# A change to a kernel

A Trainium2 kernel in Tile for eight cores. Each change is traced through the code before it is run; then its result is given, and at the end why.

## The inputs

From the reference program:

~~~python
kernel_name = 'mk_flamingo_gated_d1_seqx_r4_4de3cc'
~~~

The reference program's inputs, by name, type and shape, before any split over the cores:

~~~text
x: bfloat16 [16, 256, 512]
ctx_2048: bfloat16 [16, 256, 512]
g_xattn: bfloat16 [1]
g_ffn: bfloat16 [1]
L0_xattn_Wh: bfloat16 [4, 128, 128]
L0_xattn_wg_w: bfloat16 [512, 512]
L0_xattn_wo_w: bfloat16 [512, 512]
L0_xattn_gn_gamma: bfloat16 [512]
L0_xattn_gn_beta: bfloat16 [512]
L0_ffn_gate_w: bfloat16 [8, 512]
L0_ffn_expert_gate: bfloat16 [8, 352, 512]
L0_ffn_expert_up: bfloat16 [8, 352, 512]
L0_ffn_expert_down: bfloat16 [8, 512, 352]
L0_ffn_shared_gate: bfloat16 [704, 512]
L0_ffn_shared_up: bfloat16 [704, 512]
L0_ffn_shared_down: bfloat16 [512, 704]
~~~

## The kernel

This version passes the check below.

~~~python
import numpy as np
import concourse.bass as bass
from concourse import mybir
F32 = mybir.dt.float32
BF = mybir.dt.bfloat16
ACT = mybir.ActivationFunctionType
OP = mybir.AluOpType
AX = ("core_a", "core_b", "hbm")
X = mybir.AxisListType.X
GROUPS = [list(range(8))]
C = 112
ET = mybir.EngineType
def input_shard_spec():
    return {"x": (None, AX, None)}
def _decay_table():
    H, S = 4, 256
    gam = 1.0 - 2.0 ** (-5.0 - np.arange(H, dtype=np.float64))
    idx = np.arange(S, dtype=np.float64)
    expo = idx[None, :] - idx[:, None]
    D = np.where(expo[None] <= 0, gam[:, None, None] ** np.minimum(expo, 0)[None], 0.0)
    D = D / np.sqrt(D.sum(axis=-1))[:, None, :] / np.sqrt(128.0)
    t = D.reshape(H, 8, 32, 2, 128).transpose(1, 4, 0, 3, 2)
    return np.ascontiguousarray(t.reshape(8, 128, H * 2 * 32)).astype(np.float32)
def _consts():
    c = np.zeros((128, 128 * 3 + C), np.float32)
    c[:, 0:128] = np.eye(128)
    c[:, 128:256] = np.triu(np.ones((128, 128)), 1)
    c[:, 256:384] = 1.0
    c[:, 384:] = np.arange(C)[None, :]
    return c
def kernel(tc, ins, outs):
    nc = tc.nc
    out = outs[0]
    x = ins["x"].rearrange("b s d -> (b s) d")
    ctx = ins["ctx_2048"].rearrange("b s d -> (b s) d")
    eg = ins["L0_ffn_expert_gate"].rearrange("e i h -> (e i) h")
    eu = ins["L0_ffn_expert_up"].rearrange("e i h -> (e i) h")
    ed = ins["L0_ffn_expert_down"].rearrange("e h i -> (e h) i")
    table = nc.inline_tensor(_decay_table(), name="decay_table")
    consts_d = nc.inline_tensor(_consts(), name="small_consts")
    pid = nc.gpsimd.partition_id()
    with tc.sbuf_pool(name="cst", bufs=1) as cst, tc.sbuf_pool(name="wts", bufs=1) as wts, \
            tc.sbuf_pool(name="pha", bufs=1) as pa, tc.psum_pool(name="ps", bufs=2) as ps:
        cons = cst.tile([128, 384 + C], BF, name="cons")
        ident, tri, ones, iota = cons[:, 0:128], cons[:, 128:256], cons[:, 256:384], cons[:, 384:384 + C]
        g2b = cst.tile([128, 2], BF, name="g2b")
        tg = cst.tile([128, 2], F32, name="tg")
        gnv = cst.tile([8, 128], BF, name="gnv")
        gb = cst.tile([128, 8], F32, name="gb")
        gamf, betf = gb[:, 0:4], gb[:, 4:8]
        ones512 = cst.tile([128, 128], BF, name="ones512")
        nc.vector.memset(ones512[:], 1.0 / 512)
        mhalf = cst.tile([128, 4], F32, name="mhalf")
        gw = cst.tile([8, 512], BF, name="gw")
        gwT = cst.tile([128, 4, 8], BF, name="gwT")
        x1 = cst.tile([128, 4, 512], F32, name="x1")
        hT = cst.tile([128, 4, 512], BF, name="hT")
        wgT_p = [wts.tile([128, 4, 704], BF, name=f"wge{e}") for e in range(4)]
        wuT_p = [wts.tile([128, 4, 704], BF, name=f"wue{e}") for e in range(4)]
        wdT_p = [wts.tile([128, 3, 1024], BF, name=f"wde{e}") for e in range(4)]
        wgT_e = [wgT_p[e // 2][:, :, (e % 2) * 352:(e % 2 + 1) * 352] for e in range(8)]
        wuT_e = [wuT_p[e // 2][:, :, (e % 2) * 352:(e % 2 + 1) * 352] for e in range(8)]
        wdT_e = [wdT_p[e // 2][:, :, (e % 2) * 512:(e % 2 + 1) * 512] for e in range(8)]
        wgT_s = wts.tile([128, 4, 704], BF, name="wgs")
        wuT_s = wts.tile([128, 4, 704], BF, name="wus")
        wdT_s = wts.tile([128, 6, 512], BF, name="wds")
        def mi(dt=F32, shape=(128, 512)):
            return ps.tile(list(shape), dt, name="mi", tag="mi", bufs=2)
        xs = pa.tile([128, 4, 512], BF, name="xs")
        Wh = pa.tile([128, 4, 128], BF, name="Wh")
        wg = pa.tile([128, 4, 512], BF, name="wg", tag="wg")
        wo = pa.tile([128, 4, 512], BF, name="wo")
        mask = pa.tile([128, 256], F32, name="mask")
        V = pa.tile([128, 32, 512], BF, name="V", tag="V")
        pct_cm = tc.sbuf_pool(name="pct", bufs=1)
        pct = pct_cm.__enter__()
        pieces = [2, 4, 4, 4, 2]
        cT, owner = [], []
        for i, n in enumerate(pieces):
            t = pct.tile([128, 4, n * 256], BF, name=f"cT{i}")
            cT.append(t)
            owner += [(t, k * 256) for k in range(n)]
        def load_ct(i):
            r0 = sum(pieces[:i]) * 256
            nc.sync.dma_start_transpose(out=cT[i][:], in_=ctx[r0:r0 + pieces[i] * 256, :])
        nc.sync.dma_start(out=xs[:, 0:2, :], in_=x[0:256, :].rearrange("(j p) d -> p j d", p=128))
        nc.sync.dma_start(out=xs[:, 2:4, :], in_=x[256:512, :].rearrange("(j p) d -> p j d", p=128))
        nc.gpsimd.dma_start(out=cons[:], in_=consts_d[:, :])
        nc.sync.dma_start(out=Wh[:], in_=ins["L0_xattn_Wh"].rearrange("h d e -> d h e"))
        load_ct(0)
        nc.gpsimd.dma_start(out=mask[:], in_=table[bass.ds(pid, 1), :, :].rearrange("o p f -> (o p) f"))
        load_ct(1)
        load_ct(2)
        nc.sync.dma_start(out=wg[:], in_=ins["L0_xattn_wg_w"].rearrange("(k p) j -> p k j", p=128))
        load_ct(3)
        load_ct(4)
        nc.sync.dma_start(out=wo[:], in_=ins["L0_xattn_wo_w"].rearrange("(k p) j -> p k j", p=128))
        nc.sync.dma_start_transpose(out=wgT_s[:], in_=ins["L0_ffn_shared_gate"][:, :])
        nc.sync.dma_start_transpose(out=wuT_s[:], in_=ins["L0_ffn_shared_up"][:, :])
        nc.sync.dma_start_transpose(out=wdT_s[:, 0:5, :], in_=ins["L0_ffn_shared_down"][:, 0:640])
        nc.sync.dma_start_transpose(out=wdT_s[:, 5:6, :], in_=ins["L0_ffn_shared_down"][:, 576:704])
        for e in range(4):
            nc.sync.dma_start_transpose(out=wgT_p[e][:], in_=eg[e * 704:(e + 1) * 704, :])
            nc.sync.dma_start_transpose(out=wuT_p[e][:], in_=eu[e * 704:(e + 1) * 704, :])
            nc.sync.dma_start_transpose(out=wdT_p[e][:, 0:2, :], in_=ed[e * 1024:(e + 1) * 1024, 0:256])
            nc.sync.dma_start_transpose(out=wdT_p[e][:, 2:3, :], in_=ed[e * 1024:(e + 1) * 1024, 224:352])
        sched = tc.manual_schedule(engines={ET.PE, ET.DVE, ET.Activation, ET.Pool})
        sched.__enter__()
        warm = cst.tile([128, 1], F32, name="warm")
        nc.vector.memset(warm[:], 0.0)
        nc.scalar.activation(warm[:], warm[:], ACT.Silu)
        nc.scalar.dma_start(out=gnv[0:4, :], in_=ins["L0_xattn_gn_gamma"].rearrange("(k p) -> k p", p=128))
        nc.scalar.dma_start(out=gnv[4:8, :], in_=ins["L0_xattn_gn_beta"].rearrange("(k p) -> k p", p=128))
        nc.scalar.dma_start(out=gw[:], in_=ins["L0_ffn_gate_w"][:, :])
        nc.scalar.dma_start(out=g2b[:, 0:1], in_=ins["g_xattn"].rearrange("(o n) -> o n", o=1).to_broadcast([128, 1]))
        nc.scalar.dma_start(out=g2b[:, 1:2], in_=ins["g_ffn"].rearrange("(o n) -> o n", o=1).to_broadcast([128, 1]))
        nc.vector.memset(mhalf[:], -0.5)
        nc.vector.memset(ones512[:], 1.0 / 512)
        AT = pa.tile([128, 8, 32], BF, name="AT")
        sc = ps.tile([128, 8, 32], F32, name="sc", tag="y", bufs=1)
        def scores(b):
            t, bo = owner[b]
            for h in range(4):
                for tt in range(2):
                    nc.tensor.matmul(sc[:, h * 2 + tt, :], lhsT=t[:, h, bo + tt * 128: bo + tt * 128 + 128],
                                     rhs=qT[:, h, b * 32:(b + 1) * 32], start=(b == 0 and h == 0 and tt == 0), stop=(b == 15),
                                     skip_group_check=True)
        def values(b, act=False):
            t, bo = owner[b]
            for tt in range(2):
                vp = ps.tile([128, 512], F32, name="vp", tag="vg", bufs=3)
                for h in range(4):
                    nc.tensor.matmul(vp[:, h * 128:(h + 1) * 128], lhsT=t[:, h, bo + tt * 128: bo + tt * 128 + 128],
                                     rhs=Wh[:, h, :], start=True, stop=True)
                (nc.vector.tensor_copy if tt and not act else nc.scalar.copy)(V[:, b * 2 + tt, :], vp[:])
        xl = pa.tile([128, 4, 512], BF, name="xl", tag="xlw")
        xlT = pa.tile([128, 4, 512], BF, name="xlT", tag="xlT")
        st = pa.tile([128, 4, 6], F32, name="st")
        mv = pa.tile([128, 4, 2], F32, name="mv")
        rs = pa.tile([128, 4], F32, name="rs")
        whT = pa.tile([128, 4, 128], BF, name="whT")
        Mh = pa.tile([128, 4, 128], BF, name="Mh")
        qT = pa.tile([128, 4, 512], BF, name="qT", tag="qT")
        tp = mi(BF)
        for h in range(4):
            nc.tensor.transpose(tp[:, h * 128:(h + 1) * 128], Wh[:, h, :], ident)
        nc.scalar.copy(whT[:].rearrange("p h e -> p (h e)"), tp[:])
        mp = mi()
        for h in range(4):
            nc.tensor.matmul(mp[:, h * 128:(h + 1) * 128], lhsT=whT[:, h, :], rhs=whT[:, h, :], start=True, stop=True)
        nc.scalar.copy(Mh[:].rearrange("p h e -> p (h e)"), mp[:])
        for j in range(4):
            nc.vector.bn_stats(st[:, j, :], xs[:, j, :])
            nc.vector.bn_aggr(mv[:, j, :], st[:, j, :])
            if j % 2:
                js = slice(j - 1, j + 1)
                nc.vector.tensor_scalar(rs[:, js], mv[:, js, 1], 1e-5, None, OP.add)
                nc.gpsimd.tensor_tensor(rs[:, js], rs[:, js], mhalf[:, js], OP.pow)
        for j in range(4):
            nc.vector.tensor_scalar(xl[:, j, :], xs[:, j, :], mv[:, j, 0:1], rs[:, j:j + 1], OP.subtract, OP.mult)
        values(0)
        for h in range(4):
            tp = mi(BF)
            for j in range(4):
                nc.tensor.transpose(tp[:, j * 128:(j + 1) * 128], xl[:, j, h * 128:(h + 1) * 128], ident)
            (nc.vector.tensor_copy if h % 2 else nc.scalar.copy)(xlT[:, h, :], tp[:])
        values(1)
        for h in range(4):
            qp = mi()
            nc.tensor.matmul(qp[:], lhsT=Mh[:, h, :], rhs=xlT[:, h, :], start=True, stop=True)
            (nc.vector.tensor_copy if h % 2 else nc.scalar.copy)(qT[:, h, :], qp[:])
        for b in range(2, 10):
            values(b)
            scores(b - 2)
        nc.scalar.activation(tg[:], g2b[:], ACT.Tanh)
        scores(8)
        scores(9)
        tp = mi(BF, (128, 40))
        nc.tensor.transpose(tp[:, 0:8], gnv[:], cons[0:8, 0:8])
        for k in range(4):
            nc.tensor.transpose(tp[:, 8 + k * 8:16 + k * 8], gw[:, k * 128:(k + 1) * 128], cons[0:8, 0:8])
        nc.vector.tensor_copy(gb[:], tp[:, 0:8])
        nc.vector.tensor_copy(gwT[:].rearrange("p k e -> p (k e)"), tp[:, 8:40])
        wT = pa.tile([128, 4, 512], BF, name="wT", tag="xlw")
        bW = pa.tile([128, 4, 512], BF, name="bW")
        def gate_w(j):
            wp = mi()
            for k in range(4):
                nc.tensor.matmul(wp[:], lhsT=wg[:, k, j * 128:(j + 1) * 128], rhs=xlT[:, k, :], start=(k == 0), stop=(k == 3))
            nc.scalar.activation(wT[:, j, :], wp[:], ACT.Relu)
            nc.vector.tensor_scalar(bW[:, j, :], wT[:, j, :], betf[:, j:j + 1], None, OP.mult)
            nc.vector.tensor_scalar(wT[:, j, :], wT[:, j, :], gamf[:, j:j + 1], None, OP.mult)
        for j in range(4):
            gate_w(j)
        for b in range(10, 14):
            scores(b)
        values(10)
        values(11)
        scores(14)
        scores(15)
        am = pa.tile([128, 256], F32, name="am")
        nc.vector.tensor_tensor(am[:], sc[:].rearrange("p a s -> p (a s)"), mask[:], OP.mult)
        nc.vector.scalar_tensor_tensor(am[:], am[:], -1.0, am[:], OP.mult, OP.max)
        nc.vector.tensor_scalar(AT[:].rearrange("p a s -> p (a s)"), am[:], 1.0, None, OP.max)
        values(12, True)
        values(13, True)
        base = x1
        def base_of(j):
            bp = mi()
            for k in range(4):
                nc.tensor.matmul(bp[:], lhsT=bW[:, k, j * 128:(j + 1) * 128], rhs=wo[:, k, :], start=(k == 0), stop=(k == 3))
            nc.vector.scalar_tensor_tensor(base[:, j, :], bp[:], tg[:, 0:1], xs[:, j, :], OP.mult, OP.add)
        oso = [pa.tile([128, 2, 4, 256], BF, name="oso", tag="xlT"), pa.tile([128, 2, 4, 256], BF, name="oso1")]
        def attend(hf):
            Os = oso[hf][:, 0, :, :]
            for hp in range(2):
                oT = ps.tile([128, 2, 256], F32, name="oT", tag="oa", bufs=2)
                for hi in range(2):
                    h = hp * 2 + hi
                    for b in range(8):
                        for tt in range(2):
                            nc.tensor.matmul(oT[:, hi, b * 32:(b + 1) * 32], lhsT=V[:, (hf * 8 + b) * 2 + tt, h * 128:(h + 1) * 128],
                                             rhs=AT[:, h * 2 + tt, :], start=(tt == 0), stop=(tt == 1))
                (nc.vector.tensor_copy if hp and not hf else nc.scalar.copy)(Os[:, hp * 2:hp * 2 + 2, :], oT[:])
        attend(0)
        base_of(0)
        values(14, True)
        values(15, True)
        pct_cm.__exit__(None, None, None)
        with tc.sbuf_pool(name="pm", bufs=1) as pm:
            hh = pa.tile([128, 4, 512], BF, name="hh", tag="qT")
            G2 = pa.tile([128, 2, 4, 256], BF, name="G2", tag="wg")
            gst = [pm.tile([128, 3, 2], F32, name="gst", bufs=2) for _ in range(2)]
            rs2 = [pm.tile([128, 2], F32, name="rs2", bufs=2) for _ in range(2)]
            st2 = [pm.tile([128, 2, 6], F32, name="st2", bufs=2) for _ in range(2)]
            mv2 = [pm.tile([128, 2, 2], F32, name="mv2", bufs=2) for _ in range(2)]
            def center(hf):
                cs = slice(hf * 256, hf * 256 + 256)
                G, Os, Oq = G2[:, hf, :, :], oso[hf][:, 0, :, :], oso[hf][:, 1, :, :]
                mu = mi(F32, (128, 256))
                for h in range(4):
                    nc.tensor.matmul(mu[:], lhsT=ones512[:], rhs=Os[:, h, :], start=(h == 0), stop=(h == 3))
                for hp in range(2):
                    hs = slice(hp * 2, hp * 2 + 2)
                    nc.vector.tensor_tensor(Os[:, hs, :], Os[:, hs, :], mu[:].rearrange("p (o t) -> p o t", o=1).to_broadcast([128, 2, 256]), OP.subtract)
                    nc.scalar.activation(Oq[:, hs, :], Os[:, hs, :], ACT.Square, scale=1.0 / 64.0)
                for hp in range(2):
                    hs = slice(hp * 2, hp * 2 + 2)
                    nc.vector.tensor_tensor(G[:, hs, :], Os[:, hs, :], wT[:, hs, cs], OP.mult)
            def stats(hf):
                Oq = oso[hf][:, 1, :, :]
                sp = mi(F32, (128, 2))
                for j in range(2):
                    for h in range(4):
                        nc.tensor.matmul(sp[:, j:j + 1], lhsT=Oq[:, h, j * 128:(j + 1) * 128], rhs=ones[:, 0:1],
                                         start=(h == 0), stop=(h == 3))
                g = gst[hf]
                nc.vector.tensor_scalar(g[:, 0, :], sp[:], 4096.0 / 512, 1e-3, OP.mult, OP.add)
                nc.gpsimd.tensor_tensor(g[:, 1, :], g[:, 0, :], mhalf[:, 0:2], OP.pow)
            def project_mm(hf):
                p1s = []
                for j in range(2):
                    p1 = mi() if hf else ps.tile([128, 512], F32, name="p1", tag="vg", bufs=3)
                    for k in range(4):
                        nc.tensor.matmul(p1[:], lhsT=G2[:, hf, k, j * 128:(j + 1) * 128], rhs=wo[:, k, :], start=(k == 0), stop=(k == 3))
                    p1s.append(p1)
                return p1s
            def project_x1(hf, p1s):
                j0 = hf * 2
                nc.vector.tensor_scalar(gst[hf][:, 2, :], gst[hf][:, 1, :], tg[:, 0:1], None, OP.mult)
                for j in range(2):
                    nc.vector.scalar_tensor_tensor(x1[:, j0 + j, :], p1s[j][:], gst[hf][:, 2, j:j + 1], base[:, j0 + j, :], OP.mult, OP.add)
                    nc.vector.bn_stats(st2[hf][:, j, :], x1[:, j0 + j, :])
                    nc.vector.bn_aggr(mv2[hf][:, j, :], st2[hf][:, j, :])
                nc.vector.tensor_scalar(rs2[hf][:], mv2[hf][:, :, 1], 1e-5, None, OP.add)
                nc.gpsimd.tensor_tensor(rs2[hf][:], rs2[hf][:], mhalf[:, 0:2], OP.pow)
            def norm2(hf):
                j0 = hf * 2
                nb = pm.tile([128, 1], F32, name="nb", bufs=2)
                nc.vector.scalar_tensor_tensor(nb[:], mv2[hf][:, 1, 0:1], -1.0, rs2[hf][:, 1:2], OP.mult, OP.mult)
                nc.vector.tensor_scalar(hh[:, j0, :], x1[:, j0, :], mv2[hf][:, 0, 0:1], rs2[hf][:, 0:1], OP.subtract, OP.mult)
                nc.scalar.activation(hh[:, j0 + 1, :], x1[:, j0 + 1, :], ACT.Identity, scale=rs2[hf][:, 1:2], bias=nb[:])
            def transpose_hh(hf):
                j0 = hf * 2
                for j in range(2):
                    tp = mi(BF)
                    for h in range(4):
                        nc.tensor.transpose(tp[:, h * 128:(h + 1) * 128], hh[:, j0 + j, h * 128:(h + 1) * 128], ident)
                    (nc.scalar.copy if j else nc.vector.tensor_copy)(hT[:, :, (j0 + j) * 128:(j0 + j + 1) * 128], tp[:].rearrange("p (h t) -> p h t", h=4))
            cwb = pm.tile([128, 4, 8], BF, name="cwb")
            Ph = [pa.tile([128, 2, 8, C], BF, name="Ph", tag="bW"), None]
            sl = pm.tile([128, 2, 8], F32, name="sl")
            S = {}
            rt = {}
            bc = lambda a: a.to_broadcast([128, 2, 8])
            def logits_mm(hf):
                j0 = hf * 2
                lp = mi(F32, (128, 2, 8))
                for j in range(2):
                    for k in range(4):
                        nc.tensor.matmul(lp[:, j, :], lhsT=hT[:, k, (j0 + j) * 128:(j0 + j + 1) * 128], rhs=gwT[:, k, :], start=(k == 0), stop=(k == 3))
                r = pm.tile([128, 6, 2, 8], F32, name="r", bufs=2)
                lg, tt_, ee, sel, posm, m8 = (r[:, i, :, :] for i in range(6))
                selb = pm.tile([128, 2, 8], BF, name="selb", bufs=2)
                rt[hf] = (lg, tt_, ee, sel, posm, m8, selb)
                nc.vector.tensor_copy(lg, lp[:])
                for j in range(2):
                    nc.vector.max(m8[:, j, :], lg[:, j, :])
                nc.vector.tensor_tensor(sel, lg, bc(m8[:, :, 1:2]), OP.is_ge)
                nc.vector.tensor_copy(selb[:], sel)
                nc.vector.tensor_tensor(lg, lg, bc(m8[:, :, 0:1]), OP.subtract)
                nc.scalar.activation(tt_, lg, ACT.Tanh, scale=0.5)
                nc.vector.tensor_scalar(posm, sel, -1024.0, 1024.0, OP.mult, OP.add)
            def slots(hf):
                lg, tt_, ee, sel, posm, m8, selb = rt[hf]
                pp = mi(F32, (128, 2, 8))
                nc.tensor.matmul(pp[:, 0, :], lhsT=tri, rhs=selb[:, 0, :], start=True, stop=True)
                nc.tensor.matmul(pp[:, 1, :], lhsT=ones, rhs=selb[:, 0, :], start=True, stop=False)
                nc.tensor.matmul(pp[:, 1, :], lhsT=tri, rhs=selb[:, 1, :], start=False, stop=True)
                nc.vector.tensor_tensor(posm, posm, pp[:], OP.add)
                P = Ph[hf]
                for e in range(8):
                    for j in range(2):
                        nc.vector.tensor_scalar(P[:, j, e, :], iota, posm[:, j, e:e + 1], None, OP.is_equal)
            def weights(hf):
                lg, tt_, ee, sel, posm, m8, selb = rt[hf]
                ss = pm.tile([128, 2, 2], F32, name="ss", bufs=2)
                nc.vector.tensor_scalar(ee, tt_, -1.0, 1.0, OP.mult, OP.add)
                nc.vector.tensor_scalar(tt_, tt_, 1.0, None, OP.add)
                nc.vector.reciprocal(ee, ee)
                nc.vector.tensor_tensor(ee, ee, tt_, OP.mult)
                nc.vector.reduce_sum(ss[:, :, 0], ee, axis=X)
                nc.vector.tensor_tensor(ee, ee, sel, OP.mult)
                nc.vector.reduce_sum(ss[:, :, 1], ee, axis=X)
                nc.vector.scalar_tensor_tensor(ss[:, :, 1], ss[:, :, 0], 1e-20, ss[:, :, 1], OP.mult, OP.add)
                nc.vector.reciprocal(ss[:, :, 1], ss[:, :, 1])
                nc.vector.tensor_tensor(cwb[:, hf * 2:hf * 2 + 2, :], ee, bc(ss[:, :, 1:2]), OP.mult)
            def slot_weights(hf):
                wsl = mi(F32, (128, 8))
                for e in range(8):
                    for j in range(2):
                        nc.tensor.matmul(wsl[0:C, e:e + 1], lhsT=Ph[hf][:, j, e, :], rhs=cwb[:, hf * 2 + j, e:e + 1], start=(j == 0), stop=(j == 1))
                nc.vector.tensor_copy(sl[0:C, hf, :], wsl[0:C, :])
            def scatter_mat(hf, q):
                s4 = pm.tile([128, 4, 256], BF, name="S", bufs=4)
                tp = mi(BF, (128, 4, 256))
                for e in range(4):
                    for j in range(2):
                        nc.tensor.transpose(tp[0:C, e, j * 128:(j + 1) * 128], Ph[hf][:, j, q * 4 + e, :], ident)
                nc.scalar.copy(s4[0:C, :, :], tp[0:C, :, :])
                S[hf, q] = s4
            ob = [pm.tile([128, 2, 512], BF, name=f"ob{i}") for i in range(2)]
            ev = pa.tile([128, 2, 8, 1024], BF, name="ev", tag="V")
            acc = {}
            I0S = [0, 128, 256, 384, 512, 576]
            def shared_m(a, m, hf, c0, n):
                gu = ps.tile([128, 512], F32, name="gu", tag="vg", bufs=3)
                for half, w in ((0, wgT_s), (1, wuT_s)):
                    for k in range(4):
                        nc.tensor.matmul(gu[:, half * 256 + c0:half * 256 + c0 + n], lhsT=w[:, k, I0S[m]:I0S[m] + 128],
                                         rhs=hT[:, k, hf * 256 + c0:hf * 256 + c0 + n], start=(k == 0), stop=(k == 3))
                s = pm.tile([128, 256], BF, name="s", bufs=2)
                nc.scalar.activation(s[:, 0:n], gu[:, c0:c0 + n], ACT.Silu)
                nc.vector.tensor_tensor(a[:, m, c0:c0 + n], s[:, 0:n], gu[:, 256 + c0:256 + c0 + n], OP.mult)
            def shared_down(a, j, dst, start, stop):
                for m in range(6):
                    n = 64 if m == 4 else 128
                    nc.tensor.matmul(dst[:], lhsT=a[0:n, m, j * 128:(j + 1) * 128], rhs=wdT_s[0:n, m, :], start=start and m == 0, stop=stop and m == 5)
            def new_acc(hf):
                acc[hf] = [ps.tile([128, 512], F32, name="acc", tag="oa", bufs=2) for _ in range(2)]
            xes, gus, aes, yes = {}, {}, {}, {}
            def r_gather(hf, e):
                xp = mi(F32, (128, 4 * C))
                for c in range(4):
                    for j in range(2):
                        nc.tensor.matmul(xp[:, c * C:(c + 1) * C], lhsT=hh[:, hf * 2 + j, c * 128:(c + 1) * 128],
                                         rhs=Ph[hf][:, j, e, :], start=(j == 0), stop=(j == 1))
                xe = pm.tile([128, 4, C], BF, name="xe", bufs=2)
                nc.vector.tensor_copy(xe[:].rearrange("p c n -> p (c n)"), xp[:])
                xes[hf, e] = xe
            def r_gateup(hf, e):
                xe = xes.pop((hf, e))
                gp, up = (ps.tile([128, 3 * C], F32, name="gu", tag="vg", bufs=3) for _ in range(2))
                s = pm.tile([128, 3 * C], BF, name="se", bufs=2)
                ae = pm.tile([128, 3 * C], BF, name="ae", bufs=2)
                for p_, w in ((gp, wgT_e[e]), (up, wuT_e[e])):
                    for m, i0 in enumerate([0, 128, 224]):
                        for k in range(4):
                            nc.tensor.matmul(p_[:, m * C:(m + 1) * C], lhsT=w[:, k, i0:i0 + 128], rhs=xe[:, k, :], start=(k == 0), stop=(k == 3))
                    if p_ is gp:
                        nc.scalar.activation(s[:], gp[:], ACT.Silu)
                nc.vector.tensor_tensor(ae[:], s[:], up[:], OP.mult)
                aes[hf, e] = ae
            def r_down(hf, e):
                ae = aes.pop((hf, e))
                yp = ps.tile([128, 512], F32, name="yp", tag="y", bufs=1)
                for m in range(3):
                    n = 96 if m == 1 else 128
                    nc.tensor.matmul(yp[0:C, :], lhsT=ae[0:n, m * C:(m + 1) * C], rhs=wdT_e[e][0:n, m, :], start=(m == 0), stop=(m == 2))
                ye = pm.tile([128, 512], BF, name="ye", bufs=2)
                nc.scalar.activation(ye[0:C, :], yp[0:C, :], ACT.Copy, scale=sl[0:C, hf, e:e + 1])
                yes[hf, e] = ye
            def r_scatter(hf, e, start, stop):
                ye = yes.pop((hf, e))
                for j in range(2):
                    nc.tensor.matmul(acc[hf][j][:], lhsT=S[hf, e // 4][0:C, e % 4, j * 128:(j + 1) * 128], rhs=ye[0:C, :],
                                     start=start, stop=stop)
            def finish_tile(hf, j):
                nc.vector.scalar_tensor_tensor(ob[hf][:, j, :], acc[hf][j][:], tg[:, 1:2], x1[:, hf * 2 + j, :], OP.mult, OP.add)
            def emit(cc, hf):
                inc = cc.remote_dma_broadcast_einops(ev[:, hf, :, :], ob[hf][:].rearrange("p j d -> p (j d)"),
                                                     remote_sem=cc.sems[hf], repeat="R p f -> S p R f")
                cc.wait_inc(cc.sems[hf], inc, acquire=[ev[:, hf, :, :]])
                for j in range(2):
                    for b4 in range(4):
                        b = (hf * 2 + j) * 4 + b4
                        nc.sync.dma_start(out=out[b, :, :].rearrange("(r s) d -> s r d", r=8),
                                          in_=ev[b4 * 32:(b4 + 1) * 32, hf, :, j * 512:(j + 1) * 512])
            center(0)
            base_of(1)
            stats(0)
            p1 = project_mm(0)
            attend(1)
            project_x1(0, p1)
            base_of(2)
            base_of(3)
            norm2(0)
            transpose_hh(0)
            logits_mm(0)
            a0 = pm.tile([128, 6, 256], BF, name="a", bufs=2)
            shared_m(a0, 0, 0, 0, 256)
            slots(0)
            shared_m(a0, 1, 0, 0, 256)
            shared_m(a0, 2, 0, 0, 256)
            weights(0)
            shared_m(a0, 3, 0, 0, 256)
            scatter_mat(0, 0)
            shared_m(a0, 4, 0, 0, 256)
            slot_weights(0)
            shared_m(a0, 5, 0, 0, 256)
            r_gather(0, 0)
            new_acc(0)
            shared_down(a0, 0, acc[0][0], True, False)
            scatter_mat(0, 1)
            r_gather(0, 1)
            shared_down(a0, 1, acc[0][1], True, False)
            r_gateup(0, 0)
            a1 = pm.tile([128, 6, 256], BF, name="a", bufs=2)
            Ph[1] = pm.tile([128, 2, 8, C], BF, name="P1", tag="P")
            seq = [(hf, e) for hf in range(2) for e in range(8)]
            n = len(seq)
            with tc.collective(replica_groups=GROUPS, shared_outs=[ev[:]], sems=2) as cc:
                for i in range(n + 1):
                    if i + 2 < n:
                        r_gather(*seq[i + 2])
                    if i + 1 < n:
                        r_gateup(*seq[i + 1])
                    if i < n:
                        r_down(*seq[i])
                    if i >= 1:
                        hf, e = seq[i - 1]
                        if (hf, e) == (1, 0):
                            new_acc(1)
                        r_scatter(hf, e, start=(hf == 1 and e == 0), stop=(hf == 0 and e == 7))
                        if (hf, e) == (0, 7):
                            for j in range(2):
                                finish_tile(0, j)
                            emit(cc, 0)
                    if i == 0:
                        center(1)
                    elif i == 1:
                        stats(1)
                        project_x1(1, project_mm(1))
                    elif i == 2:
                        norm2(1)
                        transpose_hh(1)
                        logits_mm(1)
                    elif i == 3:
                        slots(1)
                        weights(1)
                    elif i == 4:
                        slot_weights(1)
                        scatter_mat(1, 0)
                    elif i == 5:
                        scatter_mat(1, 1)
                for j in range(2):
                    for m in range(6):
                        shared_m(a1, m, 1, j * 128, 128)
                    if j:
                        shared_down(a1, 0, acc[1][0], False, True)
                        finish_tile(1, 0)
                shared_down(a1, 1, acc[1][1], False, True)
                finish_tile(1, 1)
                emit(cc, 1)
                sched.__exit__(None, None, None)
~~~

## The check

Each version is built for the chip and then run in the instruction-level simulator with its race detector on. The run must end, and the outputs must be finite and agree with the reference within bounds. A version can fail by a data race, a semaphore race, a deadlock, NaN or inf, wrong values, a read of memory that it has not written, or a refusal by the build. The simulator fills memory that was never written with NaN and refuses most reads of bytes that still belong to an earlier tile. Tile gives a tile its slot at its first write; tiles of one tag take their slots in the order in which the code first writes them, while other ready work may be reordered; a deadlock over slots is found when the kernel is built.

## Change 1, to the kernel above

~~~diff
--- before.py
+++ after.py
@@ -188,22 +188,20 @@
             for k in range(4):
                 nc.tensor.matmul(wp[:], lhsT=wg[:, k, j * 128:(j + 1) * 128], rhs=xlT[:, k, :], start=(k == 0), stop=(k == 3))
             nc.scalar.activation(wT[:, j, :], wp[:], ACT.Relu)
-            nc.vector.tensor_scalar(bW[:, j, :], wT[:, j, :], betf[:, j:j + 1], None, OP.mult)
+            nc.gpsimd.tensor_scalar(bW[:, j, :], wT[:, j, :], betf[:, j:j + 1], None, OP.mult)
             nc.vector.tensor_scalar(wT[:, j, :], wT[:, j, :], gamf[:, j:j + 1], None, OP.mult)
-        for j in range(4):
-            gate_w(j)
+        gate_w(0)
+        gate_w(1)
         for b in range(10, 14):
             scores(b)
-        values(10)
-        values(11)
         scores(14)
         scores(15)
         am = pa.tile([128, 256], F32, name="am")
         nc.vector.tensor_tensor(am[:], sc[:].rearrange("p a s -> p (a s)"), mask[:], OP.mult)
         nc.vector.scalar_tensor_tensor(am[:], am[:], -1.0, am[:], OP.mult, OP.max)
         nc.vector.tensor_scalar(AT[:].rearrange("p a s -> p (a s)"), am[:], 1.0, None, OP.max)
-        values(12, True)
-        values(13, True)
+        values(10, True)
+        values(11, True)
         base = x1
         def base_of(j):
             bp = mi()
@@ -222,71 +220,72 @@
                             nc.tensor.matmul(oT[:, hi, b * 32:(b + 1) * 32], lhsT=V[:, (hf * 8 + b) * 2 + tt, h * 128:(h + 1) * 128],
                                              rhs=AT[:, h * 2 + tt, :], start=(tt == 0), stop=(tt == 1))
                 (nc.vector.tensor_copy if hp and not hf else nc.scalar.copy)(Os[:, hp * 2:hp * 2 + 2, :], oT[:])
+        G2 = pa.tile([128, 2, 4, 256], BF, name="G2", tag="wg")
+        def center(hf):
+            Os, Oq = oso[hf][:, 0, :, :], oso[hf][:, 1, :, :]
+            mu = mi(F32, (128, 256))
+            for h in range(4):
+                nc.tensor.matmul(mu[:], lhsT=ones512[:], rhs=Os[:, h, :], start=(h == 0), stop=(h == 3))
+            for hp in range(2):
+                hs = slice(hp * 2, hp * 2 + 2)
+                nc.vector.tensor_tensor(Os[:, hs, :], Os[:, hs, :], mu[:].rearrange("p (o t) -> p o t", o=1).to_broadcast([128, 2, 256]), OP.subtract)
+                nc.scalar.activation(Oq[:, hs, :], Os[:, hs, :], ACT.Square, scale=1.0 / 64.0)
+        def center_g(hf):
+            cs = slice(hf * 256, hf * 256 + 256)
+            for hp in range(2):
+                hs = slice(hp * 2, hp * 2 + 2)
+                nc.vector.tensor_tensor(G2[:, hf, hs, :], oso[hf][:, 0, hs, :], wT[:, hs, cs], OP.mult)
+        gst = [pa.tile([128, 3, 2], F32, name=f"gst{i}") for i in range(2)]
+        rs2 = [pa.tile([128, 2], F32, name=f"rs2{i}") for i in range(2)]
+        st2 = [pa.tile([128, 2, 6], F32, name=f"st2{i}") for i in range(2)]
+        mv2 = [pa.tile([128, 2, 2], F32, name=f"mv2{i}") for i in range(2)]
+        def stats(hf):
+            Oq = oso[hf][:, 1, :, :]
+            sp = mi(F32, (128, 2))
+            for j in range(2):
+                for h in range(4):
+                    nc.tensor.matmul(sp[:, j:j + 1], lhsT=Oq[:, h, j * 128:(j + 1) * 128], rhs=ones[:, 0:1],
+                                     start=(h == 0), stop=(h == 3))
+            g = gst[hf]
+            nc.vector.tensor_scalar(g[:, 0, :], sp[:], 4096.0 / 512, 1e-3, OP.mult, OP.add)
+            nc.gpsimd.tensor_tensor(g[:, 1, :], g[:, 0, :], mhalf[:, 0:2], OP.pow)
+        def project(hf, j):
+            p1 = mi() if hf else ps.tile([128, 512], F32, name="p1", tag="vg", bufs=3)
+            for k in range(4):
+                nc.tensor.matmul(p1[:], lhsT=G2[:, hf, k, j * 128:(j + 1) * 128], rhs=wo[:, k, :], start=(k == 0), stop=(k == 3))
+            return p1
+        def residual(hf, j, p1):
+            jj = hf * 2 + j
+            if j == 0:
+                nc.vector.tensor_scalar(gst[hf][:, 2, :], gst[hf][:, 1, :], tg[:, 0:1], None, OP.mult)
+            nc.vector.scalar_tensor_tensor(x1[:, jj, :], p1[:], gst[hf][:, 2, j:j + 1], base[:, jj, :], OP.mult, OP.add)
+            nc.vector.bn_stats(st2[hf][:, j, :], x1[:, jj, :])
+            nc.vector.bn_aggr(mv2[hf][:, j, :], st2[hf][:, j, :])
+            nc.vector.tensor_scalar(rs2[hf][:, j:j + 1], mv2[hf][:, j, 1:2], 1e-5, None, OP.add)
+            nc.gpsimd.tensor_tensor(rs2[hf][:, j:j + 1], rs2[hf][:, j:j + 1], mhalf[:, 0:1], OP.pow)
         attend(0)
+        gate_w(2)
+        center(0)
+        gate_w(3)
+        center_g(0)
         base_of(0)
-        values(14, True)
-        values(15, True)
+        base_of(1)
+        stats(0)
+        p1 = [project(0, 0), project(0, 1)]
+        for b in range(12, 16):
+            values(b, True)
         pct_cm.__exit__(None, None, None)
         with tc.sbuf_pool(name="pm", bufs=1) as pm:
             hh = pa.tile([128, 4, 512], BF, name="hh", tag="qT")
-            G2 = pa.tile([128, 2, 4, 256], BF, name="G2", tag="wg")
-            gst = [pm.tile([128, 3, 2], F32, name="gst", bufs=2) for _ in range(2)]
-            rs2 = [pm.tile([128, 2], F32, name="rs2", bufs=2) for _ in range(2)]
-            st2 = [pm.tile([128, 2, 6], F32, name="st2", bufs=2) for _ in range(2)]
-            mv2 = [pm.tile([128, 2, 2], F32, name="mv2", bufs=2) for _ in range(2)]
-            def center(hf):
-                cs = slice(hf * 256, hf * 256 + 256)
-                G, Os, Oq = G2[:, hf, :, :], oso[hf][:, 0, :, :], oso[hf][:, 1, :, :]
-                mu = mi(F32, (128, 256))
+            def norm2(hf, j):
+                jj = hf * 2 + j
+                nc.vector.tensor_scalar(hh[:, jj, :], x1[:, jj, :], mv2[hf][:, j, 0:1], rs2[hf][:, j:j + 1], OP.subtract, OP.mult)
+            def transpose_hh(hf, j):
+                jj = hf * 2 + j
+                tp = mi(BF)
                 for h in range(4):
-                    nc.tensor.matmul(mu[:], lhsT=ones512[:], rhs=Os[:, h, :], start=(h == 0), stop=(h == 3))
-                for hp in range(2):
-                    hs = slice(hp * 2, hp * 2 + 2)
-                    nc.vector.tensor_tensor(Os[:, hs, :], Os[:, hs, :], mu[:].rearrange("p (o t) -> p o t", o=1).to_broadcast([128, 2, 256]), OP.subtract)
-                    nc.scalar.activation(Oq[:, hs, :], Os[:, hs, :], ACT.Square, scale=1.0 / 64.0)
-                for hp in range(2):
-                    hs = slice(hp * 2, hp * 2 + 2)
-                    nc.vector.tensor_tensor(G[:, hs, :], Os[:, hs, :], wT[:, hs, cs], OP.mult)
-            def stats(hf):
-                Oq = oso[hf][:, 1, :, :]
-                sp = mi(F32, (128, 2))
-                for j in range(2):
-                    for h in range(4):
-                        nc.tensor.matmul(sp[:, j:j + 1], lhsT=Oq[:, h, j * 128:(j + 1) * 128], rhs=ones[:, 0:1],
-                                         start=(h == 0), stop=(h == 3))
-                g = gst[hf]
-                nc.vector.tensor_scalar(g[:, 0, :], sp[:], 4096.0 / 512, 1e-3, OP.mult, OP.add)
-                nc.gpsimd.tensor_tensor(g[:, 1, :], g[:, 0, :], mhalf[:, 0:2], OP.pow)
-            def project_mm(hf):
-                p1s = []
-                for j in range(2):
-                    p1 = mi() if hf else ps.tile([128, 512], F32, name="p1", tag="vg", bufs=3)
-                    for k in range(4):
-                        nc.tensor.matmul(p1[:], lhsT=G2[:, hf, k, j * 128:(j + 1) * 128], rhs=wo[:, k, :], start=(k == 0), stop=(k == 3))
-                    p1s.append(p1)
-                return p1s
-            def project_x1(hf, p1s):
-                j0 = hf * 2
-                nc.vector.tensor_scalar(gst[hf][:, 2, :], gst[hf][:, 1, :], tg[:, 0:1], None, OP.mult)
-                for j in range(2):
-                    nc.vector.scalar_tensor_tensor(x1[:, j0 + j, :], p1s[j][:], gst[hf][:, 2, j:j + 1], base[:, j0 + j, :], OP.mult, OP.add)
-                    nc.vector.bn_stats(st2[hf][:, j, :], x1[:, j0 + j, :])
-                    nc.vector.bn_aggr(mv2[hf][:, j, :], st2[hf][:, j, :])
-                nc.vector.tensor_scalar(rs2[hf][:], mv2[hf][:, :, 1], 1e-5, None, OP.add)
-                nc.gpsimd.tensor_tensor(rs2[hf][:], rs2[hf][:], mhalf[:, 0:2], OP.pow)
-            def norm2(hf):
-                j0 = hf * 2
-                nb = pm.tile([128, 1], F32, name="nb", bufs=2)
-                nc.vector.scalar_tensor_tensor(nb[:], mv2[hf][:, 1, 0:1], -1.0, rs2[hf][:, 1:2], OP.mult, OP.mult)
-                nc.vector.tensor_scalar(hh[:, j0, :], x1[:, j0, :], mv2[hf][:, 0, 0:1], rs2[hf][:, 0:1], OP.subtract, OP.mult)
-                nc.scalar.activation(hh[:, j0 + 1, :], x1[:, j0 + 1, :], ACT.Identity, scale=rs2[hf][:, 1:2], bias=nb[:])
-            def transpose_hh(hf):
-                j0 = hf * 2
-                for j in range(2):
-                    tp = mi(BF)
-                    for h in range(4):
-                        nc.tensor.transpose(tp[:, h * 128:(h + 1) * 128], hh[:, j0 + j, h * 128:(h + 1) * 128], ident)
-                    (nc.scalar.copy if j else nc.vector.tensor_copy)(hT[:, :, (j0 + j) * 128:(j0 + j + 1) * 128], tp[:].rearrange("p (h t) -> p h t", h=4))
+                    nc.tensor.transpose(tp[:, h * 128:(h + 1) * 128], hh[:, jj, h * 128:(h + 1) * 128], ident)
+                (nc.vector.tensor_copy if j else nc.scalar.copy)(hT[:, :, jj * 128:(jj + 1) * 128], tp[:].rearrange("p (h t) -> p h t", h=4))
             cwb = pm.tile([128, 4, 8], BF, name="cwb")
             Ph = [pa.tile([128, 2, 8, C], BF, name="Ph", tag="bW"), None]
             sl = pm.tile([128, 2, 8], F32, name="sl")
@@ -321,7 +320,7 @@
                 P = Ph[hf]
                 for e in range(8):
                     for j in range(2):
-                        nc.vector.tensor_scalar(P[:, j, e, :], iota, posm[:, j, e:e + 1], None, OP.is_equal)
+                        (nc.gpsimd if hf or e % 2 else nc.vector).tensor_scalar(P[:, j, e, :], iota, posm[:, j, e:e + 1], None, OP.is_equal)
             def weights(hf):
                 lg, tt_, ee, sel, posm, m8, selb = rt[hf]
                 ss = pm.tile([128, 2, 2], F32, name="ss", bufs=2)
@@ -416,16 +415,15 @@
                         b = (hf * 2 + j) * 4 + b4
                         nc.sync.dma_start(out=out[b, :, :].rearrange("(r s) d -> s r d", r=8),
                                           in_=ev[b4 * 32:(b4 + 1) * 32, hf, :, j * 512:(j + 1) * 512])
-            center(0)
-            base_of(1)
-            stats(0)
-            p1 = project_mm(0)
+            residual(0, 0, p1[0])
             attend(1)
-            project_x1(0, p1)
+            residual(0, 1, p1[1])
+            norm2(0, 0)
             base_of(2)
+            transpose_hh(0, 0)
             base_of(3)
-            norm2(0)
-            transpose_hh(0)
+            norm2(0, 1)
+            transpose_hh(0, 1)
             logits_mm(0)
             a0 = pm.tile([128, 6, 256], BF, name="a", bufs=2)
             shared_m(a0, 0, 0, 0, 256)
@@ -434,9 +432,11 @@
             shared_m(a0, 2, 0, 0, 256)
             weights(0)
             shared_m(a0, 3, 0, 0, 256)
+            slot_weights(0)
+            shared_m(a0, 4, 0, 0, 256)
             scatter_mat(0, 0)
-            shared_m(a0, 4, 0, 0, 256)
-            slot_weights(0)
+            center(1)
+            center_g(1)
             shared_m(a0, 5, 0, 0, 256)
             r_gather(0, 0)
             new_acc(0)
@@ -467,21 +467,24 @@
                                 finish_tile(0, j)
                             emit(cc, 0)
                     if i == 0:
-                        center(1)
+                        stats(1)
+                        residual(1, 0, project(1, 0))
                     elif i == 1:
-                        stats(1)
-                        project_x1(1, project_mm(1))
+                        residual(1, 1, project(1, 1))
+                        norm2(1, 0)
                     elif i == 2:
-                        norm2(1)
-                        transpose_hh(1)
+                        norm2(1, 1)
+                        transpose_hh(1, 0)
+                    elif i == 3:
+                        transpose_hh(1, 1)
                         logits_mm(1)
-                    elif i == 3:
+                    elif i == 4:
                         slots(1)
                         weights(1)
-                    elif i == 4:
+                    elif i == 6:
                         slot_weights(1)
                         scatter_mat(1, 0)
-                    elif i == 5:
+                    elif i == 7:
                         scatter_mat(1, 1)
                 for j in range(2):
                     for m in range(6):
~~~

### Trace

1. The hunks in order.
 - `gate_w`: the `bW` product moves from `nc.vector` to `nc.gpsimd` (SBUF `bW`, `wT`, `betf`).
 - Gate order: only `gate_w(0)` and `gate_w(1)` stay before `scores(10..15)`. `values(10)` and `values(11)` move behind the `AT` computation, and `values(12)` and `values(13)` move later still.
 - After `attend` is defined: `G2` (tag `wg`), `gst`, `rs2`, `st2`, `mv2` now come from `pa`. `center` is split into `center` and `center_g`, and `project`/`residual` work per tile. The order becomes `attend(0)`, `gate_w(2)`, `center(0)`, `gate_w(3)`, `center_g(0)`, `base_of(0)`, `base_of(1)`, `stats(0)`, two `project` calls, `values(12..15)`.
 - Inside `pm`: `norm2` and `transpose_hh` per tile; `nb` is gone.
 - `slots`: some one-hot rows of `P` go to `nc.gpsimd`.
 - Tail order: `residual(0, j)` is interleaved with `attend(1)`, and `center(1)`/`center_g(1)` come before `shared_m(a0, 5, ...)`.
 - Loop: the half 1 steps spread over i = 0..7.

2. `nc.gpsimd.tensor_scalar(bW[:, j, :], wT[:, j, :], betf[:, j:j + 1], ...)`. All operands are SBUF: `wT` and `bW` are `pa` tiles, and `betf` is a slice of `gb` in `cst`. The Trainium skill's PSUM page bars GpSimd from PSUM only, and none is touched. The DVE line after it overwrites `wT[:, j, :]`, so DVE needs a write-after-read wait on Pool; both are tile accesses, so the dependency tracking produces it. In `slots`, `iota`, `posm` and `P` are also SBUF. Legal.

3. Tag `wg`, one slot. `wg` is read by `gate_w(0..3)` on PE. `G2` is first written in `center_g(0)`, coded after `gate_w(3)`. The slot passes from `wg` to `G2` once the matmuls of `gate_w(3)` end, and no `G2` access precedes them. Tag `xlw`: `xl` is last read by the transposes into `xlT`, and `wT` is first written in `gate_w(0)` afterwards. Both handovers run forward.

4. Tag `bW`: `base_of(3)` is the last reader of `bW`. `Ph[0]` is first written in `slots(0)`, coded later. `base_of(0)` needs `bW[:, 0..3, :]`, and `gate_w(3)` precedes it. Closed.

5. Tag `xlT`, one slot in `pa` (bufs=1). The first tile is `xlT = pa.tile([128, 4, 512], BF, name="xlT", tag="xlT")`. The second is `oso = [pa.tile([128, 2, 4, 256], BF, name="oso", tag="xlT"), ...]`, on a line between the hunks that the diff leaves alone. Both are 4096 bytes per partition and share the single slot. Who reads `xlT`, and who first writes `oso[0]`?
 - Readers: the `qT` matmuls, then every `gate_w(j)`, through `rhs=xlT[:, k, :]`.
 - First writer of `oso[0]`: the copy in `attend(0)`, `Os[:, hp * 2:hp * 2 + 2, :]`, hp = 0, on ACT; hp = 1 is on DVE.
 In the earlier version all four `gate_w` calls precede `attend(0)`, so `xlT` is finished when `oso[0]` needs its slot. Now `gate_w(2)` and `gate_w(3)` come after `attend(0)`.

6. Could the late `gate_w` matmuls simply run ahead of the copy? The order is fixed by `tc.manual_schedule(engines={ET.PE, ET.DVE, ET.Activation, ET.Pool})`, so PE keeps code order. PE's stretch is:
 - P1: `attend(0)` matmuls into two `oT` tiles (tag `oa`, bufs=2). Both slots are free, so PE does not need the copies in order to continue.
 - P2: `gate_w(2)` matmuls into an `mi` tile. They read `xlT` and can run.
 - P3: `center(0)` matmuls, `rhs=Os[:, h, :]`, h = 0..3. They read `oso[0]`.
 - P4: `gate_w(3)` matmuls, reading `xlT`.
 P3 needs the ACT copy (heads 0 and 1) and the DVE copy (heads 2 and 3). Those need the slot of `xlT`, which is released only after all accessors of `xlT`, P4 among them. P4 stands behind P3 on PE.

7. Is there a line that breaks the cycle? A second slot for tag `xlT` would; `pa` is opened with `bufs=1`, and neither tile call gives `bufs`. A different tag on `oso[0]` would; no hunk edits it. PE reordering would; the Trainium skill's TensorE page says MATMULs start and complete in program order, with only LDWEIGHTS pulled ahead, and the schedule is fixed for PE besides. The cycle is: copy in `attend(0)` → slot release → matmul of `gate_w(3)` → (PE order) matmul of `center(0)` → copy in `attend(0)`. It holds on every schedule.

8. A shorter loop exists on ACT as well. The ACT stream is the `attend(0)` copy, the Relu of `gate_w(2)`, the Squares of `center(0)`, the Relu of `gate_w(3)`. The copy at its head cannot start, so nothing behind it moves. Even `gate_w(2)` finishing on PE frees nothing, because P4 is still an outstanding accessor.

9. Could it instead show as a read of `xlT` bytes that already belong to `oso[0]`? That would need `oso[0]` to receive the slot while readers of `xlT` are outstanding. The release depends on all accessors, so the slot is withheld. The symptom is an unsatisfiable slot wait and not a stale read.

10. Remaining places. Tag `vg`, bufs=3: `p1[0]` and `p1[1]` hold two slots until `residual(0, 0)` and `residual(0, 1)`. `values(12..15)` writes eight `vp` tiles in between, which can pass one at a time through the third slot, each freed by its ACT or DVE copy. With `act=True` all copies are on ACT and wait on nothing of `residual`. No second cycle shows.

11. `values(8..11)` come before `attend(0)`, which reads only `V` pieces 0..15, that is b = 0..7; `attend(1)` reads b = 8..15, all written before it. The `cT` pieces are last read by `values(15)`, coded before `pct_cm.__exit__`.

12. The loop for half 1. At i = 0 `project(1, 0)` uses the `G2` that `center_g(1)` wrote. `norm2(1, 0)` at i = 1 and `norm2(1, 1)` at i = 2 precede the transposes at i = 2 and 3. `slots(1)` at i = 4 precedes `r_gather(1, 0)` at i = 6. `slot_weights(1)` at i = 6 precedes `r_down(1, 0)` at i = 8. `S[1, 1]` at i = 7 precedes `r_scatter(1, 4)` at i = 13. Every read finds its write.

13. `residual` works in place on `rs2[hf][:, j:j + 1]`, DVE then Pool, with tracked dependencies. `gst[1][:, 2, :]` is written at j = 0 before j = 1 reads it. No fault here.

14. Forecast. One fault was found: tag `xlT` with a single slot is asked for by `oso[0]` in `attend(0)`, while `gate_w(3)` still has to read `xlT`, behind the `center(0)` matmuls that read `oso[0]`. It is certain and is met while the build allots slots, before any value is computed. The expected result is a deadlock.

Verdict before the run: it deadlocks (chance of passing: 3 in 100).

### Result

The version deadlocked.

~~~text
concourse.bass_interp.DeadlockException: Deadlock detected!
Tile oso_570 (needed by I-614, InstTensorCopy from kernel.py::222) is waiting for a slot of tag 'xlT' of pool 'pha' (bufs=1); all of that tag's slots are held by xlT_196.
If the tiles on a line above must be live at the same time, raise bufs= for their tag or give some of them another tag.
Core 0, ins I-654, InstActivation from kernel.py::190 deadlocked waiting for instruction I-614, InstTensorCopy from kernel.py::222 to start in instruction I-654
Core 0, ins I-655, InstTensorScalarPtr from kernel.py::191 deadlocked waiting for instruction I-654, InstActivation from kernel.py::190 to complete in instruction I-655
Core 0, ins I-656, InstTensorScalarPtr from kernel.py::192 deadlocked waiting for instruction I-654, InstActivation from kernel.py::190 to complete in instruction I-656
Core 0, ins I-656, InstTensorScalarPtr from kernel.py::192 deadlocked waiting for instruction I-655, InstTensorScalarPtr from kernel.py::191 to complete in instruction I-656
Core 0, ins I-656, InstTensorScalarPtr from kernel.py::192 deadlocked waiting for instruction I-648, InstTensorCopy from kernel.py::222 to start in instruction I-656
Core 0, ins I-658, InstMatmult from kernel.py::228 deadlocked waiting for instruction I-614, InstTensorCopy from kernel.py::222 to complete in instruction I-658
Core 0, ins I-659, InstMatmult from kernel.py::228 deadlocked waiting for instruction I-614, InstTensorCopy from kernel.py::222 to complete in instruction I-659
Core 0, ins I-659, InstMatmult from kernel.py::228 deadlocked waiting for instruction I-658, InstMatmult from kernel.py::228 to start in instruction I-659
Core 0, ins I-660, InstMatmult from kernel.py::228 deadlocked waiting for
~~~

## Trying a fix

Steps 5 to 7 found it: oso_570 is `oso[0]`, xlT_196 is `xlT`, I-614 at line 222 the ACT copy in `attend(0)`, and I-658 at line 228 a `center(0)` matmul. I-654, the Relu of `gate_w(2)`, queues behind I-614 as in step 8.

~~~diff
--- before.py
+++ after.py
@@ -209,5 +209,5 @@
                 nc.tensor.matmul(bp[:], lhsT=bW[:, k, j * 128:(j + 1) * 128], rhs=wo[:, k, :], start=(k == 0), stop=(k == 3))
             nc.vector.scalar_tensor_tensor(base[:, j, :], bp[:], tg[:, 0:1], xs[:, j, :], OP.mult, OP.add)
-        oso = [pa.tile([128, 2, 4, 256], BF, name="oso", tag="xlT"), pa.tile([128, 2, 4, 256], BF, name="oso1")]
+        oso = [pa.tile([128, 2, 4, 256], BF, name="oso", tag="qT"), pa.tile([128, 2, 4, 256], BF, name="oso1")]
         def attend(hf):
             Os = oso[hf][:, 0, :, :]
~~~

`qT` is last read by `scores(15)`, before `attend(0)`. `oso[0]` is last read by `center_g(0)` and `stats(0)`, before `norm2(0, 0)` first writes `hh`. All three tiles take 4096 bytes per partition, so one slot passes forward twice and the space total stays. `xlT` keeps its slot through `gate_w(3)`. The new risk is that three-tile chain; a fault hidden in the reordered loop or in the Pool work weighs more. Chance of passing: 88 in 100.

The patched version passed the check.

The run confirms that tag `qT` for `oso[0]` removes the deadlock and that no second fault fails the check; the patched version was not run on a chip. The patch cures the fault for the check and gives up no part of the change. It adds no wait in substance, since `norm2(0, 0)` already depends on `stats(0)` and `center_g(0)` through `residual(0, 0)`. A tag of its own for `oso[0]`, at 4096 bytes per partition, would break the same cycle, but was not run.

## Why change 1 failed

Tile releases a slot only after every accessor of the tile that holds it, and `manual_schedule` keeps PE in code order. An accessor must therefore not stand behind work that needs the slot's next tile. Tile's slot release, the fixed engine order and the message support the rule. Before the change, all four `gate_w(j)`, the last readers of `xlT`, stood before `attend(0)`, so the shared tag was harmless.

On a chip. The build stops while the instructions are being ordered, so no program exists and nothing reaches a chip.

The trace in hindsight. The forecast was right. Step 6 decided it, with step 5 supplying the shared tag and the late readers.

Step 8 is false in "A shorter loop exists on ACT as well". The Relu and Squares do not access `xlT`, so the stream listed closes no loop by itself. One closes only with PE's order, or through tag `mi` (bufs=2): `gate_w(3)`'s `wp` takes its slot after `center(0)`'s `mu`, whose first write reads `oso[0]` and so waits for the copy. That path is no shorter than the cycle of step 7, and the step does not name it.

Two small slips change nothing in the forecast. Step 1 lists `G2` among the tiles that "now come from `pa`", but `G2` was a `pa` tile before the change as well; only its line moved. Step 10 says "each freed by its ACT or DVE copy", but `values(12..15)` runs with `act=True`, so all eight copies are on ACT, as its next sentence says.

The result settles step 9's doubt: the slot is withheld, and no stale read occurs. The pass of the patched version agrees with steps 10 to 13, which found no second fault.

To carry over. When readers of a tile are moved later past the first write of another tile that takes its slot, list the old tile's late readers and check whether any of them waits, through engine order, data or another slot, for anything that needs the new tile.
